# A change to a kernel

A Trainium2 kernel in raw Bass. Each change is traced through the code before it is run; then its result is given, and at the end why.

## The inputs

From the reference program:

~~~python
kernel_name = 'mk_flamingo_gated_d2_seqx_r4_9dbcd0'
~~~

The reference program's inputs, by name, type and shape:

~~~text
x: float32 [8, 512, 256]
ctx_1024: float32 [8, 512, 256]
g_xattn: float32 [2]
g_ffn: float32 [2]
L0_xattn_gamma_media: float32 [256]
L0_xattn_beta_media: float32 [256]
L0_xattn_gamma_lat: float32 [256]
L0_xattn_beta_lat: float32 [256]
L0_xattn_Wq: float32 [256, 1024]
L0_xattn_bq: float32 [1024]
L0_xattn_Wkv: float32 [256, 2048]
L0_xattn_bkv: float32 [2048]
L0_xattn_Wo: float32 [1024, 256]
L0_xattn_bo: float32 [256]
L0_ffn_Wg: float32 [256, 16]
L0_ffn_w1: float32 [16, 256, 1024]
L0_ffn_w2: float32 [16, 1024, 256]
L1_xattn_w_q: float32 [256, 256]
L1_xattn_w_k: float32 [256, 256]
L1_xattn_w_v: float32 [256, 256]
L1_xattn_w_o: float32 [256, 256]
L1_ffn_gate_w: float32 [8, 256]
L1_ffn_gate_bias: float32 [8]
L1_ffn_w1: float32 [8, 512, 256]
L1_ffn_w2: float32 [8, 256, 512]
L1_ffn_w3: float32 [8, 512, 256]
L1_ffn_sw1: float32 [512, 256]
L1_ffn_sw2: float32 [256, 512]
L1_ffn_sw3: float32 [512, 256]
~~~

## The kernel

This version passes the check below. Parts that the changes do not touch are left out, as marked.

~~~python
from contextlib import ExitStack
import numpy as np
import concourse.bass as bass
from concourse import mybir
ALU = mybir.AluOpType
ACT = mybir.ActivationFunctionType
AX = mybir.AxisListType
F32 = mybir.dt.float32
F32R = mybir.dt.float32r
I32 = mybir.dt.int32
P = 128
B, S, D = 8, 512, 256
# ... lines 13 to 35 left out
def layer0_attention(nc, t_in, K, tg, route, x1_dram, tables, qk_dram, blocks_dram):
    ident = K.ident
    with ExitStack() as ctx:
        def sb(name, shape, dt=F32):
            return ctx.enter_context(nc.sbuf_tensor("a_" + name, shape, dt))
        def sem(name):
            return ctx.enter_context(nc.semaphore("a_" + name))
# ... lines 43 to 45 left out
        wo = [sb("wo_hi", [P, H0, D], F32R), sb("wo_lo", [P, H0, D], F32R)]
        affine = sb("affine", [P, 4, D])
        bias = sb("bias", [P, H0, 3])
        tbo = sb("tbo", [P, D])
        x_in = sb("x_in", [P, 2 * TB, D])
        y = sb("y", [P, 2 * TB, D])
        stats = sb("stats", [P, 2 * TB, 6])
        mv = sb("mv", [P, 2 * TB, 2])
        var = sb("var", [P, 2 * TB])
        rstd = sb("rstd", [P, 2 * TB])
        vtmp = sb("vtmp", [P, TB])
        consts = sb("consts", [P, 4])
        x_acc = route.x_acc
        kvT = [sb("kvT_hi", [P, DC, KV0], F32R), sb("kvT_lo", [P, DC, KV0], F32R)]
        zero = sb("zero", [P, 1024])
        blank = sb("blank", [P, RT, WIDE])
        zT = zero[:].rearrange("p (c n) -> p c n", c=DC)
        qT = [sb("qT_hi", [P, 2, S], F32R), sb("qT_lo", [P, 2, S], F32R)]
        kT = [sb("kT_hi", [P, 2, KV0], F32R), sb("kT_lo", [P, 2, KV0], F32R)]
        v = [sb("v_hi", [P, KT0, 2 * DH0], F32R), sb("v_lo", [P, KT0, 2 * DH0], F32R)]
        neg_max = sb("neg_max", [P, TB])
        row_sum = sb("row_sum", [P, 2, TB])
        inv_sum = sb("inv_sum", [P, 2, TB])
        prob = sb("prob", [P, TB, KV0])
        turned = sb("turned", [P, KV0])
        staged = [turned[:], prob[:, 1, :]]
        pT = [sb("pT_hi", [P, KT0, S], F32R), sb("pT_lo", [P, KT0, S], F32R)]
        oT = [sb("oT_hi", [P, S], F32R), sb("oT_lo", [P, S], F32R)]
        pj = ctx.enter_context(nc.psum_tensor("a_pj", [P, RING, BANK], F32))
        ps_s = ctx.enter_context(nc.psum_tensor("a_scores", [P, 2, KV0], F32))
        loaded = sem("loaded")
        lat_affine, media_affine, bias_load, wv_load, wo_load = (
            sem(name) for name in ("lat_affine", "media_affine", "bias_load", "wv_load", "wo_load"))
        cleared = sem("cleared")
        w_load = [sem("w_load_A"), sem("w_load_B")]
        w_split = sem("w_split")
        big_hi = sem("big_hi")
        wv_lo_done, wo_lo_done = sem("wv_lo_done"), sem("wo_lo_done")
        pool_step = sem("pool_step")
        set_up = sem("set_up")
        x_load = sem("x_load")
        stats_ready = sem("stats_ready")
        rstd_ready = sem("rstd_ready")
        y_ready = sem("y_ready")
        pj_full = sem("pj_full")
        pj_out = sem("pj_out")
        hi_done = sem("hi_done")
        s_full = sem("s_full")
        max_done = sem("max_done")
        exp_done = sem("exp_done")
        inv_done = sem("inv_done")
        block_turned = sem("block_turned")
        turned_out = sem("turned_out")
        turned_back = [sem("turned_back_0"), sem("turned_back_1")]
        turned_hi, turned_lo = sem("turned_hi"), sem("turned_lo")
        scaled = sem("scaled")
        bn_done = sem("bn_done")
        aggr_done = sem("aggr_done")
        acc_init = sem("acc_init")
        stored = sem("stored")
        (x_d, ctx_d, g_x, g_f, gm, bm, gl, bl, wq_d, bq_d, wkv_d, bkv_d, wo_d, bo_d) = t_in
        xv = x_d.rearrange("b (t p) d -> p b t d", p=P)
        cv = ctx_d.rearrange("b (t p) d -> p b t d", p=P)
        x1v = x1_dram.rearrange("b (t p) d -> p b t d", p=P)
        wq_v = wq_d.rearrange("(c p) (h d) -> p h c d", p=P, d=DH0)
        wk_v = wkv_d[:, 0:INNER].rearrange("(c p) (h d) -> p h c d", p=P, d=DH0)
        wv_v = wkv_d[:, INNER:].rearrange("(c p) n -> p c n", p=P)
# ... lines 113 to 118 stand in the diff
        def by_query(side, qt):
            return side[:, :, qt * P:(qt + 1) * P].rearrange("p k (a j) -> p k a j", a=4)
        def from_blocks(view):
            return view.rearrange("p (a k j) -> p k a j", a=4, k=KT0)
        def at(v4, i):
            return v4[:, bass.ds(i, 1)].rearrange("p o t d -> p (o t) d")
        FIRST = (("pro", 2), ("pro", 3), ("qk", 0), ("pro", 0), ("pro", 1), ("qk", 1), ("qk", 2))
# ... lines 126 to 142 stand in the diff
            if n == 0:
                steps = [step for step in steps if step[0] not in ("fin", "out") and step not in (("left", 3), ("right", 3))]
                steps.insert(steps.index(("qk", 2)) + 1, ("tb", 0))
            return steps
        def is_use(step):
            return step[0] in TURNS + ("qk", "v", "out", "pro", "zt", "lg", "cn", "tb") or step == ("fin", 1)
        def highs(step):
            return step[0] in TURNS + ("qk", "v", "pro") or step == ("fin", 1)
        START, HIGH_START, FIN_DONE, OUT_DONE, KEYS_DONE, TURNED, LAID = [7], [7], {}, {}, {0: 7}, {}, {}
        ROUTED = {}
        for n in range(B * H0):
            uses = [step for step in plan(n // 8, n % 8 // 2, n % 2) if is_use(step)]
            if ("qk", 2) in uses:
                KEYS_DONE[n + 1] = START[n] + max(uses.index(("qk", 1)), uses.index(("qk", 2))) + 1
            for j in range(1, 4, 2):
                if ("pro", j) in uses:
                    LAID[n, j // 2] = START[n] + uses.index(("pro", j)) + 1
            for qt in range(2, TB):
                if ("right", qt) in uses:
                    TURNED[n - (qt == 3), qt] = START[n] + uses.index(("right", qt)) + 1
            for use in (("zt", 1), ("lg", 0), ("cn", 0)):
                if use in uses:
                    ROUTED[use, n // 8 - 1] = START[n] + uses.index(use) + 1
            if n:
                FIN_DONE[n - 1] = START[n] + uses.index(("fin", 1)) + 1
                OUT_DONE[n - 1] = START[n] + uses.index(("out", 1)) + 1
            START.append(START[n] + len(uses))
            HIGH_START.append(HIGH_START[n] + sum(highs(use) for use in uses))
        TURNED[B * H0 - 1, 3], FIN_DONE[B * H0 - 1], OUT_DONE[B * H0 - 1] = START[-1] + 2, START[-1] + 3, START[-1] + 5
        def qk_dst(part, j, par):
            if j == 0:
                return qT[part][:, par]
            return kT[part][:, par, (j - 1) * S:j * S]
        block = ctx.enter_context(nc.Block())
        def batches(eng, pair):
            for b in range(B):
                for hp in range(4):
                    pair(b, hp)
        @block.sync
        def _(sp):
            dma = nc.sync.dma_start
            def load_x(b):
                dma(x_in[:, TB:, :], at(xv, b)).then_inc(x_load, 16)
            def load_ctx(b):
                dma(x_in[:, 0:TB, :], at(cv, b)).then_inc(x_load if b else media_affine, 16)
            def load_w(n, h, par):
                dma(w_stage[:, par, 0], at(wq_v, h)).then_inc(w_load[par], 16)
                dma(w_stage[:, par, 1], at(wk_v, h)).then_inc(w_load[par], 16)
            def load_row(i, row, sem_of):
                dma(affine[:, i], row.rearrange("(o d) -> o d", o=1).to_broadcast([P, D])).then_inc(sem_of, 16)
            load_x(0)
            load_row(2, gl, lat_affine)
            load_row(3, bl, lat_affine)
            load_ctx(0)
            load_w(0, 0, 0)
            load_row(0, gm, media_affine)
            load_row(1, bm, media_affine)
            with nc.allow_non_contiguous_dma(reason="columns of biases, once"):
                dma(bias[:, :, 0], bq_d.rearrange("(h p) -> p h", p=P)).then_inc(bias_load, 16)
                dma(bias[:, :, 1], bkv_d[0:INNER].rearrange("(h p) -> p h", p=P)).then_inc(bias_load, 16)
                dma(bias[:, :, 2], bkv_d[INNER:].rearrange("(h p) -> p h", p=P)).then_inc(loaded, 16)
            load_w(1, 1, 1)
            dma(tbo[:], bo_d.rearrange("(o d) -> o d", o=1).to_broadcast([P, D])).then_inc(loaded, 16)
            dma(route.wg[:], route.wg_d.rearrange("(c p) e -> p c e", p=P)).then_inc(loaded, 16)
            sp.wait_ge(w_split, 1)
            load_w(2, 2, 0)
            sp.wait_ge(w_split, 2)
            load_w(3, 3, 1)
            zero_d = tables[0].rearrange("(p k r) d -> p k (r d)", p=P, r=1024 // D)
            blank_d = tables[1].rearrange("(j p t) d -> p j (t d)", p=P, t=RT)
            def clear(n):
                if n == 0:
                    sp.wait_ge(set_up, 1)
                    sp.wait_ge(K.filled, 11)
                some = zero_d[:, n * ZEROS // 8:(n + 1) * ZEROS // 8]
                if some.shape[1]:
                    dma(some, zero[:].rearrange("p (o n) -> p o n", o=1).to_broadcast([P, some.shape[1], 1024])).then_inc(cleared, 16)
                some = blank_d[:, n * NR // 8:(n + 1) * NR // 8]
                dma(some, blank[:].rearrange("p (o t) d -> p o (t d)", o=1).to_broadcast([P, some.shape[1], RT * WIDE])).then_inc(cleared, 16)
                par, c, empty = n // 4, n // 2 % 2, (32, 96)[n % 2]
                q_none = qk_dram[par, 0, c, empty:empty + 16].rearrange("r (j k) n -> r j (k n)", k=2)
# ... lines 224 to 243 stand in the diff
                    if b:
                        sp.wait_ge(pj_out, OUT_DONE[8 * b - 1])
                        dma(at(x1v, b - 1), x_acc[:, (b - 1) % 2]).then_inc(stored, 16)
                    if b < B - 1:
                        sp.wait_ge(acc_init, b + 1)
                        load_x(b + 1)
                        load_ctx(b + 1)
            for b in range(B):
                for hp in range(4):
                    step(b, hp, 0)
                    step(b, hp, 1)
            sp.wait_ge(stored, 16 * (B - 1))
            sp.wait_ge(cleared, N_CLEARED)
        @block.gpsimd
        def _(pool):
            g = nc.gpsimd
            K.fill(nc, pool)
            for i, value in enumerate((-0.5, EPS, DH0 ** -0.5, 0.0)):
                g.memset(consts[:, i:i + 1], value).then_inc(pool_step, 1)
            g.memset(flat(blank[:]), 0.0).then_inc(K.filled, 1)
            pool.wait_ge(K.filled, 10)
            g.iota(blank[:, :, D:D + 1].rearrange("p t o -> p (t o)").bitcast(I32), pattern=[[P, RT]], base=B * S,
                   channel_multiplier=1).then_inc(K.filled, 1)
            def const(i, shape):
                return consts[:, i:i + 1].to_broadcast(shape)
            def split_w(n, par, after):
                done = 4 + 2 * n + 5 * (1 + min((n + 2) // 8, B - 1))
                pool.wait_ge(w_load[par], after)
                if not (isinstance(n, int) and n < 2):
                    pool.wait_ge(s_full, 4 * (n - 2) + 1)
                q, every, hi = flat(w_stage[:, par, 0]), flat(w_stage[:, par]), flat(wqk[0][:, par])
                g.tensor_tensor(q, q, const(2, [P, DC * DH0]), ALU.mult).then_inc(pool_step, 1)
                pool.wait_ge(pool_step, done + 1)
                g.tensor_tensor(hi, every, const(3, [P, 2 * DC * DH0]), ALU.add).then_inc(pool_step, 1)
                pool.wait_ge(pool_step, done + 2)
                g.tensor_tensor(flat(wqk[1][:, par]), every, hi.bitcast(F32), ALU.subtract).then_inc(w_split, 1)
            def inverse_std(b):
                done = 21 * b if b else 4
                lat = rstd[:, TB:]
                if b:
                    pool.wait_ge(stats_ready, 2 * b + 2)
                    g.tensor_tensor(rstd[:], var[:], const(0, [P, 2 * TB]), ALU.pow).then_inc(pool_step, 1)
                else:
                    pool.wait_ge(stats_ready, 1)
                    g.tensor_tensor(lat, var[:, TB:], const(0, [P, TB]), ALU.pow).then_inc(pool_step, 1)
                pool.wait_ge(pool_step, done + 1)
                g.tensor_tensor(vtmp[:], lat, lat, ALU.mult).then_inc(pool_step, 1)
                pool.wait_ge(pool_step, done + 2)
                g.tensor_tensor(vtmp[:], vtmp[:], flat(mv[:, TB:, 1:2]), ALU.mult).then_inc(pool_step, 1)
                pool.wait_ge(pool_step, done + 3)
                g.tensor_tensor(vtmp[:], vtmp[:], const(1, [P, TB]), ALU.add).then_inc(pool_step, 1)
                pool.wait_ge(pool_step, done + 4)
                g.tensor_tensor(vtmp[:], vtmp[:], const(0, [P, TB]), ALU.pow).then_inc(pool_step, 1)
                pool.wait_ge(pool_step, done + 5)
                g.tensor_tensor(lat, lat, vtmp[:], ALU.mult).then_inc(rstd_ready, 1)
            def spread_ctx():
                pool.wait_ge(stats_ready, 2)
                g.tensor_tensor(rstd[:, 0:TB], var[:, 0:TB], const(0, [P, TB]), ALU.pow).then_inc(rstd_ready, 1)
            def normalise(b, half):
                tiles = slice(half * TB, half * TB + TB)
                every = [P, TB, D]
                gamma = affine[:, 2 * half:2 * half + 1].to_broadcast(every)
                beta = affine[:, 2 * half + 1:2 * half + 2].to_broadcast(every)
                std = rstd[:, tiles].rearrange("p (t o) -> p t o", o=1).to_broadcast(every)
                done = 8 + 6 * (b - 1) + (0 if half else 3)
                pool.wait_ge(rstd_ready, b + 2)
                g.tensor_tensor(y[:, tiles], x_in[:, tiles], mv[:, tiles, 0:1].to_broadcast(every), ALU.subtract).then_inc(scaled, 1)
                pool.wait_ge(scaled, done + 1)
                g.tensor_tensor(y[:, tiles], y[:, tiles], gamma, ALU.mult).then_inc(scaled, 1)
                pool.wait_ge(scaled, done + 2)
                g.tensor_tensor(y[:, tiles], y[:, tiles], std, ALU.mult).then_inc(scaled, 1)
                pool.wait_ge(scaled, done + 3)
                g.tensor_tensor(y[:, tiles], y[:, tiles], beta, ALU.add).then_inc(y_ready, 4)
            pool.wait_ge(pool_step, 4)
            inverse_std(0)
            split_w(0, 0, 32)
            spread_ctx()
            split_w(1, 1, 32)
# ... lines 322 to 328 stand in the diff
                if n + 2 < 8 * B:
                    split_w(n + 2, par, 32 * (4 * b + hp) + 64)
                if (hp, par) == (0, 1) and b:
                    route_inverse_std(route, pool, b - 1)
                if (hp, par) == (1, 1) and b < B - 1:
                    inverse_std(b + 1)
                low(n, 0)
                low(n, 1)
                if b < B - 1 and (hp, par) in ((1, 1), (2, 1)):
                    if b == 0 and hp == 1:
                        pool.wait_ge(lat_affine, 32)
                        pool.wait_ge(media_affine, 48)
                    normalise(b + 1, 2 - hp)
                if (hp, par) == (3, 1) and b:
                    if b == 1:
                        pool.wait_ge(cleared, N_CLEARED)
                    route_scatter(route, pool, b - 1)
            def pair(b, hp):
                step(b, hp, 0)
                step(b, hp, 1)
            batches(pool, pair)
        @block.scalar
        def _(act):
            a = nc.scalar.activation
            dma = nc.scalar.dma_start
            dma(tg[:, 0:2], g_x.rearrange("(o d) -> o d", o=1).to_broadcast([P, 2])).then_inc(wv_load, 16)
            dma(tg[:, 2:4], g_f.rearrange("(o d) -> o d", o=1).to_broadcast([P, 2])).then_inc(wv_load, 16)
            act.wait_ge(wv_load, 32)
            a(tg[:], tg[:], ACT.Tanh).then_inc(big_hi, 1)
            act.wait_ge(x_load, 16)
            act.wait_ge(media_affine, 48)
            act.wait_ge(lat_affine, 32)
            dma(wv_in.rearrange("p (c n) -> p c n", c=DC), wv_v).then_inc(wv_load, 16)
            def use_bank(use, u, bank, n, par, b):
                kind, j = use
                src = pj[:, bank, :]
                if not highs(use):
                    return
                if use == ("qk", 0) and n < 0:
                    act.wait_ge(set_up, 2)
                act.wait_ge(pj_full, u + 1)
                if kind == "qk":
                    i = min(j, 1)
                    a(qk_dst(0, j, 1 - par), src, ACT.Identity, bias=bias[:, (n + 1) % H0, i:i + 1]).then_inc(hi_done, 1)
                elif kind == "v":
                    a(flat(v[0][:, 2 * j:2 * j + 2, :]), src, ACT.Copy).then_inc(hi_done, 1)
                elif kind in TURNS:
                    half = TURNS.index(kind)
                    a(pT[0][:, 4 * half:4 * half + 4, j * P:(j + 1) * P], src.rearrange("p (k q) -> p k q", k=4), ACT.Copy).then_inc(hi_done, 1)
                elif kind == "pro":
                    c, half = j % 2, j // 2
                    a(kvT[0][:, c, half * S:(half + 1) * S], src, ACT.Copy).then_inc(hi_done, 1)
                else:
                    a(oT[0][:], src, ACT.Copy).then_inc(hi_done, 1)
            def staged_high(n, t):
                act.wait_ge(turned_back[t], 64 * n + 64)
                a(by_query(pT[0], t), from_blocks(staged[t]), ACT.Copy).then_inc(turned_hi, 1)
            def exp(n, qt, par):
                act.wait_ge(max_done, 4 * n + qt + 1)
# ... lines 388 to 394 stand in the diff
                use_bank(use, u, u % RING, -1, 1, 0)
                if use == ("pro", 1):
                    dma(wo_in.rearrange("p (h n) -> p h n", n=D), wo_v).then_inc(wo_load, 16)
                    act.wait_ge(wv_load, 48)
                    a(flat(wv[0][:]), wv_in, ACT.Copy).then_inc(big_hi, 1)
            def step(b, hp, par):
                n = 8 * b + 2 * hp + par
                u = START[n]
                late = None
                steps = [at for at in plan(b, hp, par) if at[0] != "tr"]
                for (kind, j), following in zip(steps, steps[1:] + [None]):
                    if kind == "scores" and following[0] not in ("fin", "scores"):
                        late = j
                        continue
                    if kind == "scores":
                        exp(n, j, par)
                    elif kind == "hi":
                        staged_high(n, j)
                    elif is_use((kind, j)):
                        use_bank((kind, j), u, u % RING, n, par, b + 1)
                        u += 1
                    if late is not None and kind != "left":
                        exp(n, late, par)
                        late = None
                    if n == 1 and (kind, j) == ("scores", 1):
                        act.wait_ge(big_hi, 1)
                        act.wait_ge(wo_load, 16)
                        a(flat(wo[0][:]), wo_in, ACT.Identity, scale=tg[:, 0:1]).then_inc(big_hi, 1)
                    if b and (hp, par) == (2, 0) and (kind, j) == ("right", 2):
                        route_exponentials(route, act, b - 1)
            def pair(b, hp):
                step(b, hp, 0)
                step(b, hp, 1)
            batches(act, pair)
            for i, use in enumerate((("left", 3), ("right", 3), ("fin", 1))):
                use_bank(use, START[8 * B] + i, (START[8 * B] + i) % RING, 8 * B, 0, 0)
        @block.vector
        def _(dve):
            ve = nc.vector
            def lo(out, ps, hi_ap, bias_ap=None):
                if bias_ap is None:
                    return ve.tensor_tensor(out, ps, hi_ap.bitcast(F32), ALU.subtract)
                return ve.scalar_tensor_tensor(out, ps, bias_ap, hi_ap.bitcast(F32), ALU.add, ALU.subtract)
            def use_bank(use, u, k, bank, n, par, b):
                kind, j = use
                src = pj[:, bank, :]
                if highs(use):
                    dve.wait_ge(hi_done, k + 1)
                else:
                    dve.wait_ge(pj_full, u + 1)
                if kind == "qk":
                    i = min(j, 1)
                    lo(qk_dst(1, j, 1 - par), src, qk_dst(0, j, 1 - par), bias[:, (n + 1) % H0, i:i + 1]).then_inc(pj_out, 1)
                elif kind == "v":
                    lo(flat(v[1][:, 2 * j:2 * j + 2, :]), src, flat(v[0][:, 2 * j:2 * j + 2, :])).then_inc(pj_out, 1)
                elif kind in TURNS:
                    half = TURNS.index(kind)
                    side = [pT[i][:, 4 * half:4 * half + 4, j * P:(j + 1) * P] for i in range(2)]
                    lo(side[1], src.rearrange("p (k q) -> p k q", k=4), side[0]).then_inc(pj_out, 1)
                elif kind == "pro":
                    c, half = j % 2, j // 2
                    span = slice(half * S, (half + 1) * S)
                    lo(kvT[1][:, c, span], src, kvT[0][:, c, span]).then_inc(pj_out, 1)
                elif kind == "out":
                    if j == 0:
                        dve.wait_ge(pj_out, u)
                        dve.wait_ge(acc_init, (n - 1) // 8 + 1)
                        dve.wait_ge(inv_done, n)
                    for t in range(2):
                        tile = x_acc[:, (n - 1) // 8 % 2, 2 * j + t]
                        last = ve.scalar_tensor_tensor(tile, src[:, t * D:(t + 1) * D], inv_sum[:, 1 - par, 2 * j + t:2 * j + t + 1], tile, ALU.mult, ALU.add)
                    last.then_inc(pj_out, 1)
                elif kind == "tb":
                    dve.wait_ge(loaded, 16 * N_CONST)
                    ve.tensor_tensor(tbo[:], tbo[:], src[:, 0:D], ALU.add).then_inc(pj_out, 1)
                    dve.wait_ge(pj_out, u + 1)
                    dve.wait_ge(big_hi, 1)
                    ve.tensor_scalar(tbo[:], tbo[:], tg[:, 0:1], None, ALU.mult).then_inc(set_up, 1)
                elif kind == "zt":
                    if n // 8 == 1 and j == 0:
                        dve.wait_ge(cleared, N_CLEARED)
                    ve.tensor_copy(zT[:, j], src).then_inc(pj_out, 1)
                elif kind == "lg":
                    ve.tensor_copy(flat(route.logits[:]), src[:, 0:TB * E0]).then_inc(pj_out, 1)
                elif kind == "cn":
                    ve.tensor_copy(flat(route.counts[:]), src[:, 0:2 * TB * E0]).then_inc(pj_out, 1)
                else:
                    lo(oT[1][:], src, oT[0][:]).then_inc(pj_out, 1)
# ... lines 483 to 491 stand in the diff
            def row_max(n, qt):
                dve.wait_ge(s_full, 4 * n + qt + 1)
                ve.tensor_reduce(neg_max[:, qt:qt + 1], ps_s[:, qt % 2, :], AX.X, ALU.max, negate=True).then_inc(max_done, 1)
            def invert_sums(n, par):
                dve.wait_ge(exp_done, 4 * n + 4)
                ve.reciprocal(inv_sum[:, par, :], row_sum[:, par, :]).then_inc(inv_done, 1)
            def first_statistics(half):
                done, tiles = 4 * (1 - half), slice(half * TB, half * TB + TB)
                for t in range(half * TB, half * TB + TB):
                    ve.bn_stats(stats[:, t, :], x_in[:, t, :]).then_inc(bn_done, 1)
                for i in range(TB):
                    dve.wait_ge(bn_done, done + i + 1)
                    ve.bn_aggr(mv[:, half * TB + i, :], stats[:, half * TB + i, :]).then_inc(aggr_done, 1)
                dve.wait_ge(aggr_done, done + TB)
                spread = flat(mv[:, tiles, 1:2])
                ve.tensor_scalar(var[:, tiles], spread, EPS, None, ALU.add).then_inc(stats_ready, 1)
            def statistics(b, part):
                T = 2 * TB
                if part == 0:
                    dve.wait_ge(x_load, 32 * b + 16)
                for t in ((0, 1, 2), (3, 4, 5), (6, 7))[part]:
                    if t:
                        dve.wait_ge(bn_done, T * b + t)
                    ve.bn_stats(stats[:, t, :], x_in[:, t, :]).then_inc(bn_done, 1)
                    if t:
                        ve.bn_aggr(mv[:, t - 1, :], stats[:, t - 1, :]).then_inc(aggr_done, 1)
                if part < 2:
                    return
                dve.wait_ge(bn_done, T * b + T)
                dve.wait_ge(aggr_done, T * b + T - 1)
                ve.tensor_scalar(var[:, 0:T - 1], flat(mv[:, 0:T - 1, 1:2]), EPS, None, ALU.add).then_inc(stats_ready, 1)
                ve.bn_aggr(mv[:, T - 1, :], stats[:, T - 1, :]).then_inc(aggr_done, 1)
                dve.wait_ge(aggr_done, T * b + T)
                ve.tensor_scalar(var[:, T - 1:], flat(mv[:, T - 1:, 1:2]), EPS, None, ALU.add).then_inc(stats_ready, 1)
            def centre(tiles):
                for t in tiles:
                    gamma = affine[:, 2 * (t // TB)]
                    ve.scalar_tensor_tensor(y[:, t, :], x_in[:, t, :], mv[:, t, 0:1], gamma, ALU.subtract, ALU.mult).then_inc(scaled, 1)
            def rescale(b, tiles):
                dve.wait_ge(rstd_ready, b + 2 if b else 2 - tiles[0] // TB)
                for t in tiles:
                    dve.wait_ge(scaled, 8 * b + (t + TB) % 8 + 1)
                    beta = affine[:, 2 * (t // TB) + 1]
                    ve.scalar_tensor_tensor(y[:, t, :], y[:, t, :], rstd[:, t:t + 1], beta, ALU.mult, ALU.add).then_inc(y_ready, 1)
            def init_acc(b):
                if b == 0:
                    dve.wait_ge(wv_lo_done, 1)
                    dve.wait_ge(set_up, 3)
                if b >= 2:
# ... lines 541 to 584 left out
                        use_bank((kind, j), u, k, u % RING, n, par, b + 1)
                        u, k = u + 1, k + highs((kind, j))
                    at, after = (hp, par), (kind, j)
                    if after == ("tr", 0):
                        if at == (0, 0) and b or at == (0, 1) and not b:
                            init_acc(b)
                        elif at == (0, 1) and b:
                            route_measure(route, dve, b - 1)
                        elif at == (1, 0) and ahead:
                            statistics(b + 1, 0)
                        elif at == (1, 1) and ahead:
                            statistics(b + 1, 2)
                        elif at == (2, 0) and b:
                            dve.wait_ge(pj_out, ROUTED[("lg", 0), b - 1])
                            route_relate(route, dve, b - 1)
                        elif at == (3, 0) and b:
                            dve.wait_ge(pj_out, ROUTED[("cn", 0), b - 1])
                            route_add_up(route, dve, b - 1)
                    elif after == ("scores", 2):
                        if at == (0, 1) and not b:
                            dve.wait_ge(big_hi, 3)
                            ve.scalar_tensor_tensor(flat(wo[1][:]), wo_in, tg[:, 0:1], flat(wo[0][:]).bitcast(F32), ALU.mult, ALU.subtract).then_inc(wo_lo_done, 1)
                        elif at == (0, 1):
                            route_normalise(route, dve, b - 1)
                        elif at == (1, 0) and ahead:
                            statistics(b + 1, 1)
                        elif at == (2, 0) and b:
                            route_number(route, dve, b - 1)
                            route_choose(route, dve, b - 1)
                        elif at == (3, 0) and b:
                            route_number_rows(route, dve, b - 1)
                    elif after == ("scores", 3):
                        if at == (3, 1) and b:
                            route_locate(route, dve, b - 1)
                            route_keep(route, dve, b - 1)
            def pair(b, hp):
                step(b, hp, 0)
                step(b, hp, 1)
            batches(dve, pair)
            n, u = 8 * B, START[8 * B]
            invert_sums(n - 1, 1)
            for i, use in enumerate((("left", 3), ("right", 3), ("fin", 1), ("out", 0), ("out", 1))):
                use_bank(use, u + i, HIGH_START[n] + i, (u + i) % RING, n, 0, 0)
        @block.tensor
        def _(pe):
            t = nc.tensor
            def free_bank(u):
                if u >= RING:
                    pe.wait_ge(pj_out, u - RING + 1)
# ... lines 634 to 640 stand in the diff
                return last
            def use_bank(use, u, bank, n, par, b, hp):
                kind, j = use
                dst = pj[:, bank, :]
                if kind == "qk" and (n, int(j != 1)) in LAID:
                    pe.wait_ge(pj_out, LAID[n, int(j != 1)])
                if kind == "qk" and j == 0:
                    pe.wait_ge(w_split, n + 2)
                elif kind == "v" and j == 0:
                    pe.wait_ge(wv_lo_done, 1)
                elif kind == "tb":
                    pe.wait_ge(loaded, 16 * N_CONST)
                    pe.wait_ge(wo_load, 16)
                elif kind == "out" and j == 0:
                    pe.wait_ge(wo_lo_done, 1)
                    pe.wait_ge(pj_out, FIN_DONE[n - 1])
                elif kind == "lg":
                    pe.wait_ge(pj_out, ROUTED[("zt", 1), n // 8 - 1])
                elif kind == "pro" and j in (2, 0):
                    pe.wait_ge(y_ready, 8 * b + (4 if j == 2 else 8))
                elif kind == "left":
                    pe.wait_ge(exp_done, 4 * (n - (j == 3)) + j + 1)
                if use != ("fin", 1):
                    free_bank(u)
                if kind == "qk":
                    span = (slice(S, KV0), slice(0, S), slice(S, KV0))[j]
                    for c in range(DC):
                        last = mm3(t, dst, wqk[0][:, 1 - par, min(j, 1), c], wqk[1][:, 1 - par, min(j, 1), c],
                                   kvT[0][:, c, span], kvT[1][:, c, span], c == 0, c == DC - 1)
                elif kind == "v":
                    for kt in (2 * j, 2 * j + 1):
                        for c in range(DC):
                            two = slice(hp * 256, hp * 256 + 256) if isinstance(hp, int) else bass.ds(hp * 256, 256)
                            last = mm3(t, dst[:, (kt % 2) * 256:(kt % 2) * 256 + 256],
                                       kvT[0][:, c, kt * P:(kt + 1) * P], kvT[1][:, c, kt * P:(kt + 1) * P],
                                       wv[0][:, c, two], wv[1][:, c, two], c == 0, c == DC - 1)
                elif kind == "pro":
                    c, half = j % 2, j // 2
                    for tt in range(TB):
                        last = t.transpose(dst[:, tt * P:(tt + 1) * P], y[:, half * TB + tt, c * P:(c + 1) * P], ident[:])
                elif kind in TURNS:
                    for k in range(4):
                        kt = 4 * TURNS.index(kind) + k
                        last = t.transpose(dst[:, k * P:(k + 1) * P], prob[:, j, kt * P:(kt + 1) * P], ident[:])
                elif kind == "out":
                    for tt in (2 * j, 2 * j + 1):
                        q = slice(tt * P, (tt + 1) * P)
                        last = mm3(t, dst[:, (tt % 2) * D:(tt % 2) * D + D], oT[0][:, q], oT[1][:, q],
                                   wo[0][:, (n - 1) % H0], wo[1][:, (n - 1) % H0], True, True)
# ... lines 690 to 759 left out
        def sem(n):
            return ctx.enter_context(nc.semaphore(name + n))
# ... lines 762 to 906 left out
        def sem(name):
            return ctx.enter_context(nc.semaphore("r_" + name))
# ... lines 909 to 1022 left out
def layer0_experts(nc, route, x1_dram, d_in, w1_d, w2_d, d_out, K):
    with ExitStack() as ctx:
        def sb(name, shape, dt=F32):
            return ctx.enter_context(nc.sbuf_tensor("e_" + name, shape, dt))
        def sem(name):
            return ctx.enter_context(nc.semaphore("e_" + name))
# ... lines 1029 to 1048 left out
        def steps(eng, step):
# ... lines 1050 to 1061 left out
        def _(sp):
# ... lines 1063 to 1083 left out
            steps(sp, step)
            sp.wait_ge(x1_stored, 16)
        @block.gpsimd
        def _(pool):
# ... lines 1088 to 1098 left out
            steps(pool, step)
# ... lines 1100 to 1104 left out
        def _(act):
# ... lines 1106 to 1136 left out
            steps(act, step)
        @block.vector
        def _(dve):
# ... lines 1140 to 1183 left out
            steps(dve, step)
            result(E0 - 1, E0 // 2 - 1, 1)
        @block.tensor
        def _(pe):
# ... lines 1188 to 1231 left out
            steps(pe, step)
# ... lines 1233 to 1239 left out
def layer1_attention(nc, x1_dram, ctx_d, wqT_d, wkT_d, wvT_d, woT_d, route_row, route_w, d_out, tg, x3_dram, result_mv, qk_dram, K):
    with ExitStack() as ctx:
        def sb(name, shape, dt=F32):
            return ctx.enter_context(nc.sbuf_tensor("c_" + name, shape, dt))
        def sem(name):
            return ctx.enter_context(nc.semaphore("c_" + name))
        prob = sb("prob", [P, KT1, 2, S])
        spare = prob[:].rearrange("p k o n -> p (k o) n")
# ... lines 1248 to 1313 left out
        def turned(ap):
# ... lines 1315 to 1323 left out
        def _(sp):
            dma = nc.sync.dma_start
            def load_x(b):
                dma(x[:, b % 4], xv[:, b]).then_inc(x_load[b % 2], 16)
            def load_ctx(b):
                dma(c_in[:], cv[:, b]).then_inc(c_load, 16)
            def keep(kind, c, b):
# ... lines 1331 to 1336 left out
                for odd in range(2):
                    half = stage[64 * odd:64 * odd + 64, side].bitcast(F32)
                    dma(rows[odd][:, 0:4:3] if kind == "k" else rows[odd][:, 0:2], half).then_inc(staged[side], 16)
                    dma(rows[odd][:, 1] if kind == "k" else rows[odd][:, 3], half[:, 0]).then_inc(staged[side], 16)
            def set_rows(quarter, b):
# ... lines 1342 to 1347 left out
                for kind, rows in enumerate((q_rows, k_rows)):
                    dma(rows[:, 2 * quarter:2 * quarter + 2].bitcast(F32), qk_dram[b % 2, kind, c][:, pairs]).then_inc(rows_set[quarter], 16)
            def set_max(g):
                sp.wait_ge(x_out, TURN["max", g % 4, g // 4] + 1)
                pairs = slice(2 * (g % 4), 2 * (g % 4) + 2)
                for odd in range(2):
                    for part in range(2):
                        at = 64 * odd + 32 + part
                        dma(q_rows[at:at + 1, pairs].bitcast(F32), max_rows[part][2 * odd:2 * odd + 2, g % 2].bitcast(F32)).then_inc(max_set[g % 2], 16)
            def store(b):
                sp.wait_ge(x_out, TURN["out", 1, b] + 1)
                dma(x3v[:, b], x[:, b % 4]).then_inc(stored, 16)
            load_x(0)
            load_ctx(0)
            for i, w in enumerate((wqT_d, wkT_d, wvT_d)):
                dma(w_in[:, i], w.rearrange("(c p) n -> p c n", p=P)).then_inc(w_load, 16)
            dma(wo_in, woT_d.rearrange("(c p) n -> p c n", p=P)).then_inc(w_load, 16)
# ... lines 1365 to 1413 left out
        def _(pool):
# ... lines 1415 to 1437 left out
            def prob_low(n, kt):
                pool.wait_ge(hi_act, 3 * n + kt)
                g.tensor_tensor(flat(pT[1][:, kt - 1]), flat(prob[:, kt]), flat(pT[0][:, kt - 1]).bitcast(F32), ALU.subtract).then_inc(lo_pool, 1)
# ... lines 1441 to 1468 left out
        def _(act):
# ... lines 1470 to 1500 left out
            def exp(n, kt):
# ... lines 1502 to 1506 left out
                a(flat(prob[:, kt]), flat(ps_s[:]), ACT.Exp).then_inc(exp_done, 1)
            def prob_high(n, kt):
# ... lines 1509 to 1511 left out
                a(flat(pT[0][:, kt - 1]), flat(prob[:, kt]), ACT.Copy).then_inc(hi_act, 1)
# ... lines 1513 to 1584 left out
        def _(dve):
# ... lines 1586 to 1618 left out
            def finish(i, b):
                f = 8 * b + i
                name = ("fin", i, b)
                src = turned(side(name))
# ... lines 1623 to 1750 left out
        def _(pe):
# ... lines 1752 to 1795 left out
            def turn_sums(i, b):
                pe.wait_ge(o_copied, 8 * b + i + 1)
                dst = turned(side_bank(("fin", i, b)))
# ... lines 1799 to 1843 left out
            def first_values(n):
# ... lines 1845 to 1849 left out
                for odd in range(2):
                    last = t_.matmul(ps_v[0:VW, n % 2], window(n, 0, odd).bitcast(F32), prob[:, 0, odd], start=odd == 0, stop=False)
# ... lines 1852 to 1954 left out
        def sem(name):
            return ctx.enter_context(nc.semaphore("g_" + name))
# ... lines 1957 to 2040 left out
        def sem(name):
            return ctx.enter_context(nc.semaphore("m_" + name))
# ... lines 2043 to 2047 left out
def layer1_experts(nc, K, w1_d, w3_d, w2_d, ffn, z, acc, rows, weight, tile_expert, tg, rows_in, out_dram):
    with ExitStack() as ctx:
        def sb(name, shape, dt=F32):
            return ctx.enter_context(nc.sbuf_tensor("m_" + name, shape, dt))
        def sem(name):
            return ctx.enter_context(nc.semaphore("m_" + name))
# ... lines 2054 to 2098 left out
        def _(sp):
            dma = nc.sync.dma_start
            def load(slot, j, src):
                dma(w_in[:, slot, j].rearrange("p (c f) -> p c f", c=src.shape[1]), src).then_inc((w2_load if j == 2 else w_load)[slot], 16)
            def expert(j):
                return sp.value_load(tile_expert[0:1, j:j + 1], min_val=0, max_val=E1 - 1)
            def load_rows(n):
# ... lines 2106 to 2108 left out
                dma(row_in[:, j % SIDES].rearrange("p t d -> p (t d)"), in_v[:, j]).then_inc(row_load[n % 2], 16)
            def keep(n):
                sp.wait_ge(o_out, n + 1)
                dma(out_v[:, n], acc[:, tokens(n)]).then_inc(kept, 16)
# ... lines 2113 to 2125 left out
            for j in range(NA, NS):
                dma(out_v[:, j], acc[:, RT * j:RT * j + RT]).then_inc(kept, 16)
# ... lines 2128 to 2151 left out
            for j in range(NA, NS):
                dma(acc[:, RT * j:RT * j + RT], out_v[:, j]).then_inc(back, 16)
# ... lines 2154 to 2366 left out
        self.before = sb("before", [P, P])
# ... lines 2368 to 2387 left out
def flamingo(nc, t_in, out):
    with ExitStack() as ctx:
# ... lines 2390 to 2398 left out
        with ExitStack() as routed:
            route_row = routed.enter_context(nc.sbuf_tensor("route_row", [P, NT], I32))
            route_w = routed.enter_context(nc.sbuf_tensor("route_w", [P, NT], F32))
            with ExitStack() as routing:
# ... lines 2403 to 2405 left out
                layer0_attention(nc, tuple(t_in[n] for n in (
                    "x", "ctx_1024", "g_xattn", "g_ffn", "L0_xattn_gamma_media", "L0_xattn_beta_media", "L0_xattn_gamma_lat",
                    "L0_xattn_beta_lat", "L0_xattn_Wq", "L0_xattn_bq", "L0_xattn_Wkv", "L0_xattn_bkv", "L0_xattn_Wo", "L0_xattn_bo")),
                    K, tg, route, x1, (rows0_in, rows1_in), qk, dram("blocks_dram", (2, P, KV0)))
# ... lines 2410 to 2436 left out
~~~

## The check

Each version is built for the chip and then run in the instruction-level simulator with its race detector on. The run must end, and the outputs must be finite and agree with the reference within bounds. A version can fail by a data race, a semaphore race, a deadlock, NaN or inf, wrong values, a read of memory that it has not written, or a refusal by the build. The simulator fills memory that was never written with NaN and refuses most reads of bytes that still belong to an earlier tile. The race detector takes semaphore waits and drains, with what follows from them, as order. Queue order serves between TensorE's matmuls and transposes, except in the row-tile case below; on another engine it does not order a compute instruction's write after an earlier compute instruction's read, whatever the distance. It also counts as data races, when nothing orders them, two engines on one PSUM bank and 32-partition quadrant, reads included; two matmuls from different row tiles of one tiling mode into one bank and quadrant; and two Pool instructions in which different Q7 cores both read or both write the same 16 partitions, the cores being counted from each operand's start partition. A wait on an engine's compute instruction covers its earlier compute instructions. Most reads of SBUF or PSUM bytes last written under another tensor's name are refused, padding included.

## Change 1, to the kernel above

~~~diff
--- before.py
+++ after.py
@@ -113,6 +113,7 @@
         wo_v = wo_d.rearrange("(h p) n -> p h n", p=DH0)
         N_CONST = 3
         TURNS = ("left", "right")
+        TILES = 2
         wv_in, wo_in = x_acc[:].rearrange("p a t d -> p (a t d)"), flat(y[:])
         ZEROS = tables[0].shape[0] * D // (P * 1024)
         N_CLEARED = 16 * sum(1 for n in range(8) if (n + 1) * ZEROS // 8 > n * ZEROS // 8) + 16 * 8 * 3
@@ -126,17 +127,17 @@
         def plan(b, hp, par):
             n = 8 * b + 2 * hp + par
             if par == 0:
-                steps = "scores0 turn3 qk0 qk1 scores1 tr0 fin0 tr1 scores2 fin1 hi0 scores3 qk2 v0 v1 hi1 v2 out0 turn2 v3 out1"
+                steps = "scores0 turn3 qk0 qk1 scores1 tr0 fin0 tr1 scores2 fin1 scores3 qk2 v0 hi0 v1 v2 hi1 out0 turn2 v3 out1"
             elif hp == 1 and b:
-                steps = "scores0 turn3 qk0 zt0 scores1 tr0 fin0 tr1 scores2 fin1 hi0 zt1 scores3 lg0 qk1 qk2 out0 turn2 hi1 out1"
+                steps = "scores0 turn3 qk0 zt0 zt1 scores1 tr0 fin0 tr1 scores2 fin1 scores3 lg0 qk1 qk2 hi0 out0 turn2 hi1 out1"
             elif hp == 2 and b:
-                steps = "scores0 turn3 qk0 scores1 tr0 fin0 tr1 scores2 fin1 hi0 cn0 scores3 qk1 qk2 out0 turn2 hi1 out1"
+                steps = "scores0 turn3 qk0 scores1 tr0 fin0 tr1 scores2 fin1 cn0 scores3 qk1 qk2 hi0 out0 turn2 hi1 out1"
             elif hp < 3:
-                steps = "scores0 turn3 qk0 scores1 tr0 fin0 tr1 scores2 fin1 hi0 scores3 qk1 qk2 out0 turn2 hi1 out1"
+                steps = "scores0 turn3 qk0 scores1 tr0 fin0 tr1 scores2 fin1 scores3 qk1 qk2 hi0 out0 turn2 hi1 out1"
             elif b < B - 1:
-                steps = "scores0 turn3 pro2 scores1 pro3 scores2 pro0 tr0 fin0 tr1 scores3 fin1 qk0 pro1 hi0 qk2 out0 qk1 turn2 hi1 out1"
+                steps = "scores0 turn3 pro2 scores1 pro3 scores2 pro0 tr0 fin0 tr1 scores3 fin1 qk0 pro1 qk2 out0 hi0 qk1 turn2 hi1 out1"
             else:
-                steps = "scores0 turn3 scores1 tr0 fin0 tr1 scores2 fin1 hi0 scores3 out0 turn2 hi1 out1"
+                steps = "scores0 turn3 scores1 tr0 fin0 tr1 scores2 fin1 scores3 hi0 out0 turn2 hi1 out1"
             for qt in "23":
                 steps = steps.replace("turn" + qt, "left" + qt + " right" + qt)
             steps = [(step[:-1], int(step[-1])) for step in steps.split()]
@@ -224,20 +225,23 @@
                 dma(q_none, zero[0:16].rearrange("p (o n) -> p o n", o=1).to_broadcast([16, 2, 1024])).then_inc(cleared, 16)
                 k_ones = qk_dram[par, 1, c, empty:empty + 16].rearrange("r j (k n) -> r (j k) n", n=P)
                 dma(k_ones, K.ones[0:16].rearrange("p (o n) -> p o n", o=1).to_broadcast([16, 16, P])).then_inc(cleared, 16)
+            def write_blocks(n, t):
+                sp.wait_ge(block_turned, TILES * n + t + 1)
+                dma(blocks_dram[t], turned[:] if t == 0 else prob[:, 0, :]).then_inc(turned_out, 16)
             def regroup(n, t):
-                sp.wait_ge(block_turned, 2 * n + t + 1)
-                dma(blocks_dram[t], turned[:] if t == 0 else prob[:, 0, :]).then_inc(turned_out, 16)
-                sp.wait_ge(turned_out, 32 * n + 16 * t + 16)
+                sp.wait_ge(turned_out, 16 * (TILES * n + t + 1))
                 rows = blocks_dram[t].rearrange("(a i) (c f) -> c i a f", a=4, c=4)
                 for c in range(4):
                     dma(staged[t][32 * c:32 * c + 32].rearrange("i (a f) -> i a f", a=4), rows[c]).then_inc(turned_back[t], 16)
             def step(b, hp, par):
                 n, h = 8 * b + 2 * hp + par, (2 * hp + par + 4) % H0
+                write_blocks(n, 0)
+                write_blocks(n, 1)
                 regroup(n, 0)
+                regroup(n, 1)
                 if n + 4 < 8 * B:
                     sp.wait_ge(w_split, n + 3)
                     load_w(n + 4, h, par)
-                regroup(n, 1)
                 if b == 0:
                     clear(n)
                 if (hp, par) == (0, 1):
@@ -322,7 +326,7 @@
             pool.wait_ge(big_hi, 2)
             g.tensor_tensor(flat(wv[1][:]), wv_in, flat(wv[0][:]).bitcast(F32), ALU.subtract).then_inc(wv_lo_done, 1)
             def low(n, t):
-                pool.wait_ge(turned_hi, 2 * n + t + 1)
+                pool.wait_ge(turned_hi, TILES * n + t + 1)
                 g.tensor_tensor(by_query(pT[1], t), from_blocks(staged[t]), by_query(pT[0], t).bitcast(F32), ALU.subtract).then_inc(turned_lo, 1)
             def step(b, hp, par):
                 n = 8 * b + 2 * hp + par
@@ -388,7 +392,7 @@
                 if n and qt >= 2:
                     act.wait_ge(pj_full, TURNED[n - 1, qt])
                 elif n and qt == 1:
-                    act.wait_ge(turned_lo, 2 * n)
+                    act.wait_ge(turned_lo, TILES * (n - 1) + qt + 1)
                 a(prob[:, qt, :], ps_s[:, qt % 2, :], ACT.Exp, bias=neg_max[:, qt:qt + 1],
                   accum_out=row_sum[:, par, qt:qt + 1]).then_inc(exp_done, 1)
             for u, use in enumerate(FIRST):
@@ -483,9 +487,9 @@
             def turn_blocks(n, t):
                 dve.wait_ge(exp_done, 4 * n + t + 1)
                 if t == 0 and n:
-                    dve.wait_ge(turned_lo, 2 * n - 1)
+                    dve.wait_ge(turned_lo, TILES * (n - 1) + 1)
                 elif t == 1:
-                    dve.wait_ge(block_turned, 2 * n + 1)
+                    dve.wait_ge(block_turned, TILES * n + 1)
                 out = turned[:] if t == 0 else prob[:, 0, :]
                 ve.transpose(out.rearrange("p (c k j) -> p k c j", c=4, k=KT0),
                              prob[:, t, :].rearrange("p (k c j) -> p k c j", k=KT0, c=4)).then_inc(block_turned, 1)
@@ -634,7 +638,7 @@
             def finish(n, par, bank, part):
                 if part == 0:
                     pe.wait_ge(pj_out, TURNED[n, 3])
-                    pe.wait_ge(turned_lo, 2 * n + 2)
+                    pe.wait_ge(turned_lo, TILES * n + TILES)
                 for kt in range(4 * part, 4 * part + 4):
                     d = slice(par * DH0, (par + 1) * DH0)
                     last = mm3(t, pj[:, bank, :], v[0][:, kt, d], v[1][:, kt, d], pT[0][:, kt, :], pT[1][:, kt, :], kt == 0, kt == KT0 - 1)
~~~

### Trace

1. The hunks, in order.
 - `TILES = 2` is a new constant.
 - `plan` moves `hi0` later in every step kind and `zt1` ahead of `scores1`. This touches `turned_hi`, the `pj` ring, and the computed `START`, `TURNED`, `ROUTED`.
 - On the sync queue, `regroup` is split into `write_blocks` and `regroup`. `step` now runs write 0, write 1, regroup 0, regroup 1, then `load_w`. This touches `turned`, `prob[:, 0]`, `prob[:, 1]`, `blocks_dram`, `block_turned`, `turned_out`, `turned_back`.
 - Pool `low`: the count for `turned_hi` is rewritten.
 - ACT `exp`: the count for `turned_lo` is rewritten.
 - DVE `turn_blocks`: the counts for `turned_lo` and `block_turned` are rewritten.
 - PE `finish`: the count for `turned_lo` is rewritten.

2. The rewritten counts, with TILES = 2.
 - `low` waits 2n+t+1, as before.
 - `exp` at qt 1 waits 2(n-1)+2 = 2n, as before.
 - `turn_blocks` at t 0 waits 2(n-1)+1 = 2n-1, and at t 1 waits 2n+1, both as before.
 - `finish` waits 2n+2, as before.
 - In `regroup`, 16(2n+t+1) equals the old 32n+16t+16.
 No number changes; only the issue points around them do.

3. Could the moved `hi` steps deadlock? ACT handles `hi0` after `v0` or `qk2`, and `hi1` later in the same step. `staged_high(n, 0)` waits `turned_back[0] >= 64n+64`, four DMAs of 16 per step, so 64 at n=0 and 128 at n=1. Sync reaches them after `block_turned` 2n+1 and 2n+2. DVE produces those at `tr0` and `tr1`, which need `exp_done` 4n+1 and 4n+2, from exps that ACT issues before either `hi`. At n=1, `exp(1, 1)` waits `turned_lo` 2, made by `low(0, 1)` after `hi1` of step 0, earlier in ACT's order. At n=63 the order is `scores3 hi0 out0 turn2 hi1`, and both highs come after `tr1`. No cycle appears here.

4. Could the later `load_w` starve Pool? `split_w(n+2)` needs the weights that step n-2 loaded. At n=2 it handles weights 4, loaded by sync step 0 after `w_split` 3. Pool's `split_w(2)` runs in its step 0 before `low(0, 0)`, and needs the load issued after `w_split` 1, before the loop. So `w_split` 3 arrives independently of the regroup. Sync step 0 then loads 4, and Pool step 2 finds it. That queue closes.

5. `zt1` beside `zt0`: `ROUTED` is computed from the same `plan` lists, so PE's `pj_out` wait for `lg` follows the new position. `zt` writes `zT[:, j]`, which aliases `zero`. The first such write is guarded by `dve.wait_ge(cleared, N_CLEARED)` at j 0, and `zt1` follows it. The PE lines of `zt` are left out, so their own waits cannot be judged.

6. Reuse between steps. May write 0 of step n+1 overwrite `blocks_dram[0]` while regroup 0 of step n reads it? The write waits `block_turned` 2n+3; DVE gives it after `turned_lo` 2n+1; Pool gives that after `turned_hi` 2n+1; ACT gives that after `turned_back[0]` 64n+64, when all four reads have landed. For t=1, `block_turned` 2n+4 follows `exp_done` 4n+6, whose exp waits `turned_lo` 2n+2. Both halves are ordered.

7. Buffers for t=1 in one step. Write 1 reads `prob[:, 0]`, and the next writer is `exp(n+1, 0)`, behind `staged_high(n, 1)` on ACT, hence after `turned_back[1]`. Regroup 1 issues only after `turned_out` 16(2n+2). Regroup 1 overwrites `prob[:, 1]`, whose transpose was covered by `block_turned` 2n+2. These hold.

8. Now `turned_out`. At n=0 the sync queue does:
 - wait `block_turned` 1; issue `dma(blocks_dram[0], turned[:])`, +16;
 - wait `block_turned` 2; issue `dma(blocks_dram[1], prob[:, 0, :])`, +16;
 - wait `turned_out` 16; issue the four reads of `blocks_dram[0]`.
 Does anything make write 0 complete before write 1 may increment? The wait between them is on `block_turned` 2, from DVE's second transpose. DVE needs `exp_done` 2 and `block_turned` 1 for it, neither of which depends on write 0's completion. Both DMAs can be in flight, on one semaphore.

9. Can the wait for 16 be met by the wrong increments? The Trainium skill, "DMA: Bandwidth & Descriptors", says that two DMAs in flight sharing a semaphore can let the later one's engine increments fill the count for the earlier, and that one queue does not order completions. So `turned_out` 16 may be write 1's increments, or a mixture. Before the diff, write 1 was issued after the wait for 16(2n+1), so this wait had only one possible source.

10. The same at n=5: the earlier total is 160, since step 4's final wait was 160. Writes 10 and 11 raise it to 192, and regroup 0 waits 176, an intermediate value between two unordered increments. At n=63 the total before is 2016 and the wait is 2032, again intermediate. The fault recurs in all 64 steps. Only the second wait, 16(2n+2), covers a full total.

11. What depends on it: the regroup 0 DMAs read `blocks_dram[0]` and overwrite `turned[:]`, while write 0 may still be reading `turned` and writing `blocks_dram[0]`. A data hazard therefore follows from the ambiguous wait. Its root is the semaphore itself: the wait can be met by different increments, whatever the timing.

12. Do other shared semaphores suggest this pattern is harmless? `w_load[par]` gets two DMAs, but its readers wait for 32 per load, a full total. `turned_back[t]` gets four, waited at 64n+64, also a total. `wv_load` is waited at 32 before its third DMA is issued. Each avoids an intermediate wait, which the new `turned_out` use does not.

13. Forecast: the recounted waits and the later `hi0` look sound, and no deadlock is found. The certain fault is the intermediate `turned_out` wait in `regroup(n, 0)`, with two unordered writes outstanding, present from step 0. The data race on `turned` and `blocks_dram[0]` is its consequence and ranks second. A semaphore race is expected first.

Verdict before the run: it fails with a semaphore race (chance of passing: 4 in 100).

### Result

The version failed with a semaphore race.

~~~text
SemaphoreRace: SP (I-78) waits for semaphore $132 a_turned_out >= 16, which can be met by SP (I-74) (incremented it to 16) and also by SP (I-76) (incremented it to 32): on hardware the wait may pass after either.
~~~

## Trying a fix

Steps 8 and 9 found this fault: SP's I-74 and I-76 are likely write 0 and write 1 of step n = 0, and either raises `$132 a_turned_out` to the 16 that I-78 awaits. Each `t` needs its own semaphore, counted 16(n+1); this keeps both writes in flight.

~~~diff
--- before.py
+++ after.py
@@ -96,5 +96,5 @@
         inv_done = sem("inv_done")
         block_turned = sem("block_turned")
-        turned_out = sem("turned_out")
+        turned_out = [sem("turned_out_0"), sem("turned_out_1")]
         turned_back = [sem("turned_back_0"), sem("turned_back_1")]
         turned_hi, turned_lo = sem("turned_hi"), sem("turned_lo")
@@ -228,7 +228,7 @@
             def write_blocks(n, t):
                 sp.wait_ge(block_turned, TILES * n + t + 1)
-                dma(blocks_dram[t], turned[:] if t == 0 else prob[:, 0, :]).then_inc(turned_out, 16)
+                dma(blocks_dram[t], turned[:] if t == 0 else prob[:, 0, :]).then_inc(turned_out[t], 16)
             def regroup(n, t):
-                sp.wait_ge(turned_out, 16 * (TILES * n + t + 1))
+                sp.wait_ge(turned_out[t], 16 * (n + 1))
                 rows = blocks_dram[t].rearrange("(a i) (c f) -> c i a f", a=4, c=4)
                 for c in range(4):
~~~

Each semaphore now has one write in flight: the next write with the same `t` is issued after SP has passed the wait for 16(n+1). The regroup reads and the overwriting of `turned` then follow write 0's completion. One more semaphore is used, and a left-out use of `turned_out` would break the build, though none is likely. The moved `hi0` and `zt1` steps could still hide a fault, but the printed waits order them, so a pass is expected. Chance of passing: 90 in 100.

The patched version passed the check.

The pass bears out the two semaphores, and the printed order still lets both writes be in flight together; the patched version was not run on a chip. It cures the fault and gives up only one more semaphore. "either raises `$132 a_turned_out` to the 16" holds for either write landing alone; in the message I-76 is recorded as reaching 32, on top of I-74's 16. That no left-out line uses `turned_out` was a guess, as was "likely"; no use broke the run. "the printed waits order them" claimed too much: the PE lines of `zt` are left out, so for `zt1` it rested on lines not shown.

## Why change 1 failed

The rule is in the Trainium skill's page "DMA: Bandwidth & Descriptors": two DMAs in flight on one semaphore can fill each other's counts. Before the change, the wait for `32 * n + 16 * t + 16` stood between the two writes, so only one was in flight. A chip would be exposed too: regroup 0 could read stale `blocks_dram[0]` and overwrite `turned` while write 0 still reads it (not run on hardware).

The trace in hindsight. The forecast was right, and by the real cause. Steps 8 and 9 decided it. The counts 160, 176 and 192 at n=5, and 2016 and 2032 at n=63, recount correctly.

Step 3 is false for one step in "ACT handles `hi0` after `v0` or `qk2`": at n=63 the plan has neither, and `hi0` follows `scores3`, as its own n=63 order shows. At `hp` 3, `par` 1 of the other batches `out0` stands between `qk2` and `hi0`, but ACT issues nothing for `out0`. No deadlock follows from this.

Step 1 is inexact about `plan`. It omits that `hi1` moves behind `v2` in the `par` 0 steps. The values of `START` and `TURNED` do not change, since `hi` steps are not uses and `zt1` moves only within its step; what changes is `ROUTED` for `zt1` and `FIN_DONE`, because `zt1` now precedes `fin1`. Both are computed from the same lists, so the forecast is unaffected.

Step 5 left the PE lines of `zt` open because they are left out. The patched version keeps the moved `zt1`, and its pass settles that doubt for the checker.

The data hazard of step 11 is absent in the patched version, where the wait for 16(n+1) on the first semaphore covers write 0 alone.

To carry over. When a change issues a second DMA on a semaphore before the wait for the first, check whether that wait is below the count that the semaphore reaches once all the DMAs in flight have landed. An unchanged count can then be met by the wrong one.
